# Run-time choice between two and three matmul passes in both feed-forward stages, from the largest low part of the split weights

A Trainium2 kernel in raw Bass, reviewed for correctness before it was run.

## The reference

~~~python
import numpy as np
import jax
import jax.numpy as jnp
def _softmax(x, axis=-1):
    return jax.nn.softmax(x, axis=axis)
def _gelu(x):
    return jax.nn.gelu(x, approximate=True)
def _silu(x):
    return jax.nn.silu(x)
def _sigmoid(x):
    return jax.nn.sigmoid(x)
def _layernorm(x, axis=-1, eps=1e-05):
    m = jnp.mean(x, axis=axis, keepdims=True)
    v = jnp.var(x, axis=axis, keepdims=True)
    return (x - m) / jnp.sqrt(v + eps)
def _scatter_add(tgt, idx, src, axis=0):
    return tgt.at[idx].add(src)
def _segment_sum(src, seg, n):
    return jax.ops.segment_sum(src, seg, n)
kernel_name = 'mk_sandwich_d1_jaxref_r4_cc52a4'
def setup_inputs(seed: int=0):
    np.random.seed(seed)
    _w = jnp.asarray
    def _L0_attn_setup():
        import jax, jax.numpy as jnp
        import numpy as np
        import math
        D_MODEL = 256
        NUM_HEADS = 16
        key = jax.random.key(seed)
        k1, k2, k3 = jax.random.split(key, 3)
        B, S = (2, 512)
        x = jax.random.normal(k1, (B, S, D_MODEL), dtype=jnp.float32)
        W_kqv = jax.random.normal(k2, (D_MODEL, 3 * D_MODEL), dtype=jnp.float32) * (1.0 / math.sqrt(D_MODEL))
        m = jax.random.normal(k3, (NUM_HEADS, 1, 1), dtype=jnp.float32)
        return {'x': x, 'W_kqv': W_kqv, 'm': m}
    _L0_attn_in = _L0_attn_setup()
    def _L0_ffn_setup():
        import jax, jax.numpy as jnp
        import numpy as np
        D_IN, D_HID = (256, 1024)
        def _ternary(key, shape):
            return jax.random.randint(key, shape, -1, 2).astype(jnp.float32)
        def _tlin(x, w, s):
            return jnp.einsum('bsi,oi->bso', x, w) * s
        key = jax.random.key(seed)
        ks = jax.random.split(key, 12)
        inv = lambda fan: 1.0 / np.sqrt(fan).astype(np.float32)
        return {'x': jax.random.normal(ks[0], (4, 512, D_IN), dtype=jnp.float32), 'w1_w': _ternary(ks[1], (D_HID, D_IN)), 'w1_s': jax.random.uniform(ks[2], (D_HID,), dtype=jnp.float32) * inv(D_IN), 'w2_w': _ternary(ks[3], (D_HID, D_IN)), 'w2_s': jax.random.uniform(ks[4], (D_HID,), dtype=jnp.float32) * inv(D_IN), 'h1_w': _ternary(ks[5], (D_HID, D_HID)), 'h1_s': jax.random.uniform(ks[6], (D_HID,), dtype=jnp.float32) * inv(D_HID), 'h2_w': _ternary(ks[7], (D_HID, D_HID)), 'h2_s': jax.random.uniform(ks[8], (D_HID,), dtype=jnp.float32) * inv(D_HID), 'w3_w': _ternary(ks[9], (D_IN, D_HID)), 'w3_s': jax.random.uniform(ks[10], (D_IN,), dtype=jnp.float32) * inv(D_HID)}
    _L0_ffn_in = _L0_ffn_setup()
    _d = {'L0_attn_x': _L0_attn_in['x'], 'L0_attn_W_kqv': _L0_attn_in['W_kqv'], 'L0_attn_m': _L0_attn_in['m'], 'L0_ffn_w1_w': _L0_ffn_in['w1_w'], 'L0_ffn_w1_s': _L0_ffn_in['w1_s'], 'L0_ffn_w2_w': _L0_ffn_in['w2_w'], 'L0_ffn_w2_s': _L0_ffn_in['w2_s'], 'L0_ffn_h1_w': _L0_ffn_in['h1_w'], 'L0_ffn_h1_s': _L0_ffn_in['h1_s'], 'L0_ffn_h2_w': _L0_ffn_in['h2_w'], 'L0_ffn_h2_s': _L0_ffn_in['h2_s'], 'L0_ffn_w3_w': _L0_ffn_in['w3_w'], 'L0_ffn_w3_s': _L0_ffn_in['w3_s']}
    _x0 = _d['L0_attn_x']
    _d['L0_attn_x'] = jax.random.normal(jax.random.fold_in(jax.random.key(seed), 1), (2, 2048, 256), dtype=_x0.dtype)
    del _x0
    return _d
def reference(L0_attn_x, L0_attn_W_kqv, L0_attn_m, L0_ffn_w1_w, L0_ffn_w1_s, L0_ffn_w2_w, L0_ffn_w2_s, L0_ffn_h1_w, L0_ffn_h1_s, L0_ffn_h2_w, L0_ffn_h2_s, L0_ffn_w3_w, L0_ffn_w3_s):
    def _L0_attn_ref(x, W_kqv, m):
        import jax, jax.numpy as jnp
        import numpy as np
        import math
        D_MODEL = 256
        NUM_HEADS = 16
        B, S, D = x.shape
        H = NUM_HEADS
        hd = D // H
        scale = math.sqrt(D)
        kqv = x @ W_kqv
        k, q, v = jnp.split(kqv, 3, axis=-1)
        q = q.reshape(B, S, H, hd)
        k = k.reshape(B, S, H, hd)
        v = v.reshape(B, S, H, hd)
        rel = (jnp.arange(S)[None, :] - jnp.arange(S)[:, None]).astype(x.dtype)
        bias = m[None, :, :, :] * rel[None, None, :, :]
        score = jnp.einsum('bqhd,bkhd->bhqk', q, k) / scale + bias
        causal = jnp.tril(jnp.ones((S, S), dtype=bool))
        score = jnp.where(causal[None, None, :, :], score, -jnp.inf)
        attn = jax.nn.softmax(score, axis=-1)
        out = jnp.einsum('bhqk,bkhd->bqhd', attn, v).reshape(B, S, D)
        return out
    def _L0_ffn_ref(x, w1_w, w1_s, w2_w, w2_s, h1_w, h1_s, h2_w, h2_s, w3_w, w3_s):
        import jax, jax.numpy as jnp
        import numpy as np
        D_IN, D_HID = (256, 1024)
        def _ternary(key, shape):
            return jax.random.randint(key, shape, -1, 2).astype(jnp.float32)
        def _tlin(x, w, s):
            return jnp.einsum('bsi,oi->bso', x, w) * s
        h = jax.nn.silu(_tlin(x, w1_w, w1_s)) * _tlin(x, w2_w, w2_s)
        h = jax.nn.gelu(_tlin(h, h1_w, h1_s), approximate=False)
        h = jax.nn.gelu(_tlin(h, h2_w, h2_s), approximate=False)
        return _tlin(h, w3_w, w3_s)
    x = L0_attn_x
    x = x + _layernorm(_L0_attn_ref(_layernorm(x, axis=-1), L0_attn_W_kqv, L0_attn_m), axis=-1)
    x = x + _layernorm(_L0_ffn_ref(_layernorm(x, axis=-1), L0_ffn_w1_w, L0_ffn_w1_s, L0_ffn_w2_w, L0_ffn_w2_s, L0_ffn_h1_w, L0_ffn_h1_s, L0_ffn_h2_w, L0_ffn_h2_s, L0_ffn_w3_w, L0_ffn_w3_s), axis=-1)
    return x
_drawn_inputs = setup_inputs
def setup_inputs(seed=0):
    import zlib
    import numpy as np
    out = dict(_drawn_inputs(seed))
    spreads = {}
    factors = {}
    for name, (base, spread) in spreads.items():
        noise = np.random.default_rng([zlib.crc32(name.encode()), seed]).standard_normal(out[name].shape)
        drawn = base * np.exp(spread * noise) if base else spread * noise
        out[name] = jnp.asarray(drawn.astype(out[name].dtype))
    for name, factor in factors.items():
        out[name] = (out[name] * factor).astype(out[name].dtype)
    return out
~~~

## The kernel before

This version passed the check below.

Parts that the change does not touch are left out, as marked.

~~~python
import concourse.bass as bass
from concourse import mybir
from contextlib import ExitStack
F32 = mybir.dt.float32
F32R = mybir.dt.float32r
BF16 = mybir.dt.bfloat16
ALU = mybir.AluOpType
ACT = mybir.ActivationFunctionType
AX = mybir.AxisListType
B, S, D = 2, 2048, 256
H = 16
HD = D // H
HID = 1024
P = 128
TB = 512
NT = TB // P
BLOCKS = B * S // TB
QB = S // TB
ST = S // P
DC = D // P
HC = HID // P
GH = 4
HG = H // GH
GROUPS = B * HG
VW = 32
EPS = 1e-5
SCORE_SCALE = 1.0 / D ** 0.5
R_MIX = 3 * HD
R_CUT = R_MIX + 2 * QB
R_ALL = R_CUT + 2
HALF = 64
MASK = -1.0e30
STATS = 3
def layernorm_stats(nc, dve, x_of, st, mv, done, base):
    for t in range(NT):
        last = nc.vector.bn_stats(st[:, t, :], x_of(t))
    last.then_inc(done, 1)
    dve.wait_ge(done, base + 1)
    dve.sem_inc(done, 1)
    for t in range(NT):
        last = nc.vector.bn_aggr(mv[:, t, :], st[:, t, :])
    last.then_inc(done, 1)
def inverse_deviation(nc, pool, mv, tmp, rs, env, done, base):
    nc.gpsimd.tensor_tensor(tmp[:, :], mv[:, :, 1], env["eps"][:, :], ALU.add).then_inc(done, 1)
    pool.wait_ge(done, base + 1)
    nc.gpsimd.tensor_tensor(rs[:, :], tmp[:, :], env["neg_half"][:, :], ALU.pow).then_inc(done, 1)
def stage_projections(nc, env):
    consts, kst, qst, vs = env["consts"], env["kst"], env["qst"], env["vs"]
    x, w_kqv, m = env["x"], env["w_kqv"], env["m"]
    with ExitStack() as ctx:
        def sb(name, shape, dt=F32):
            return ctx.enter_context(nc.sbuf_tensor(f"qkv_{name}", shape, dt))
        def bank(name, shape=(P, TB)):
            return ctx.enter_context(nc.psum_tensor(f"qkv_{name}", list(shape), F32))
        def sem(name):
            return ctx.enter_context(nc.semaphore(f"qkv_{name}"))
# ... lines 57 to 104 left out
        STORES = 2 * 3 * DC + HG
# ... lines 106 to 136 left out
        @block.gpsimd
        def _(pool):
            nc.gpsimd.memset(env["eps"][:, :], EPS)
            nc.gpsimd.memset(env["neg_half"][:, :], -0.5).then_inc(half_done, 1)
            for u in range(2):
                pool.dma_start(xs[u][:, :, :], x_blocks[u]).then_inc(x_in[u], 16)
            pool.wait_ge(half_done, 1)
            def one(g, u, load):
                pool.wait_ge(stats, STATS * g + STATS)
                inverse_deviation(nc, pool, mv[u], tmp[u], rs[u], env, rstd, 2 * g)
                if load:
                    pool.wait_ge(xn_done, g + 1)
                    pool.dma_start(xs[u][:, :, :], x_blocks[g + 2]).then_inc(x_in[u], 16)
            with pool.Fori(0, BLOCKS // 2 - 1) as r:
                for u in range(2):
# ... lines 152 to 155 left out
        def _(dve):
# ... lines 157 to 166 left out
            dve.wait_ge(w_hi_done, 1)
            nc.vector.tensor_tensor(w_lo[:, :, :], w_raw[:, :, :], w_hi[:, :, :].bitcast(F32), ALU.subtract).then_inc(w_lo_done, 1)
            nc.vector.tensor_copy(env["ident_b"][:, :], ident)
            nc.vector.tensor_copy(env["mask_kq"][:, :], consts[:, P:2 * P])
# ... lines 171 to 175 left out
            dve.wait_ge(m_done, 2)
            nc.vector.tensor_scalar(m_a[:, :], sel[:, 0:QB], m_hi[:, :].bitcast(F32), None, ALU.mult).then_inc(m_done, 1)
            dve.wait_ge(m_done, 3)
            nc.vector.scalar_tensor_tensor(m_b[:, :], sel[:, QB:2 * QB], m_lo[:, :], m_a[:, :], ALU.mult, ALU.add).then_inc(m_done, 1)
# ... lines 180 to 184 left out
            def normalise(g, u):
                dve.wait_ge(rstd, 2 * g + 2)
                for t in range(NT):
                    last = nc.vector.tensor_scalar(xn[u][:, t, :], xs[u][:, t, :], mv[u][:, t, 0:1], rs[u][:, t:t + 1],
                                                   ALU.subtract, ALU.mult)
                last.then_inc(xn_done, 1)
            def x_lo(g, u):
                for c in range(DC):
                    dve.wait_ge(xh_done, DC * g + c + 1)
                    nc.vector.tensor_tensor(xl[u][:, c, :], ps_x[c][:, :], xh[u][:, c, :].bitcast(F32), ALU.subtract).then_inc(xl_done, 1)
            def kq_lo(g, u, c):
                dve.wait_ge(kqh_done, 2 * DC * g + c + 1)
# ... lines 197 to 218 left out
        def _(act):
            act.wait_ge(w_in, 64)
            nc.scalar.activation(w_hi[:, :, :], w_raw[:, :, :], ACT.Copy).then_inc(w_hi_done, 1)
            act.wait_ge(v_ones, 2)
            act.sem_inc(v_done, 2)
            def x_hi(g, u):
                for c in range(DC):
                    act.wait_ge(x_t, DC * g + c + 1)
                    nc.scalar.activation(xh[u][:, c, :], ps_x[c][:, :], ACT.Copy).then_inc(xh_done, 1)
            def body(g, u, more):
                act.wait_ge(out_free, g + 1)
                for c in range(2 * DC):
                    act.wait_ge(kq_ps, 2 * DC * g + c + 1)
                    nc.scalar.activation(kqh[u][:, c, :], ps_kq[c][:, :], ACT.Copy,
                                         scale=1.0 if c < DC else SCORE_SCALE).then_inc(kqh_done, 1)
                if more:
                    x_hi(g + 1, 1 - u)
# ... lines 236 to 284 left out
MAX_UNITS = [(t, p, c, e) for t in range(ST) for p in range(GH // 2) for c in range(t // NT + 1) for e in range(2)]
STEPS = [(i, j) for i in range(QB) for j in range(NT * (i + 1))]
PER_STEP = len(MAX_UNITS) // len(STEPS)
LEAD = 80
RING = 3
P_SLOTS = 4
LOADS = 2 * GH + 2
CUTS = 2 * GH
def first_step(i):
    return NT * i * (i + 1) // 2
def max_events(first, last):
    ends = [sum(GH * NT * (i + 1) for i in range(b + 1)) for b in range(QB)]
    out = []
# ... lines 298 to 328 left out
UNITS_PROLOGUE = len(ring_events(prologue_schedule()))
UNITS_GROUP = len(ring_events(group_schedule(True)))
RING_START = RING + (-UNITS_PROLOGUE) % RING
# ... lines 332 to 334 left out
def stage_attention(nc, env):
    kst, qst, vs, att = env["kst"], env["qst"], env["vs"], env["att"]
    with ExitStack() as ctx:
        def sb(name, shape, dt=F32):
            return ctx.enter_context(nc.sbuf_tensor(f"att_{name}", shape, dt))
        def bank(name, shape=(P, TB)):
            return ctx.enter_context(nc.psum_tensor(f"att_{name}", list(shape), F32))
        def sem(name):
            return ctx.enter_context(nc.semaphore(f"att_{name}"))
# ... lines 344 to 407 left out
        def _(act):
            act.sem_inc(exp_done, 2)
            act.sem_inc(o_copied, 1)
            def group(n, u, more):
                for s, (i, j) in enumerate(STEPS):
                    if s == 1 and more:
                        act.wait_ge(pv_done, len(STEPS) * n + P_SLOTS)
                        loads(act, n + 1, 1 - u)
                    skip = max(0, (j - NT * i) * P)
                    for p in range(2):
                        act.wait_ge(scores_ps, 2 * len(STEPS) * n + 2 * s + p + 1)
                        if p == 0:
                            act.wait_ge(pv_done, len(STEPS) * n + s + 1)
                        nc.scalar.activation(probs[s % P_SLOTS][:, 2 * p:2 * p + 2, skip:TB], ps_s[p][:, :, skip:TB],
                                             ACT.Exp).then_inc(exp_done, 1)
# ... lines 423 to 425 left out
            def copy_out(n, i):
                last_step = first_step(i + 1) - 1
                act.wait_ge(pv_done, len(STEPS) * n + last_step + 1 + P_SLOTS)
                nc.scalar.activation(o_t[:, :], ps_o[:, :], ACT.Copy).then_inc(o_copied, 1)
            with act.Fori(0, GROUPS // 2 - 1) as r:
# ... lines 431 to 435 left out
        def _(dve):
# ... lines 437 to 439 left out
            def run(schedule, q0, bank0, n, u):
                q = k = 0
                for what, arg, ahead in schedule:
# ... lines 443 to 445 left out
                    if what == "finish":
                        dve.wait_ge(ring_used, q)
                        nc.vector.tensor_reduce(neg_max[arg % 2][:, 0:GH, :], part_max[:, :, NT * arg:NT * (arg + 1), 0:arg + 1],
                                                op=ALU.max, axis=AX.X, negate=True).then_inc(max_done, 1)
                        continue
                    dve.wait_ge(ring_ps, q + 1)
                    if what == "max":
                        t, p, c, e = arg
                        w = P * (t % NT + 1) if c == t // NT else TB
                        nc.vector.reduce_max(part_max[:, 2 * p + e, t, c:c + 1], ring[bank][:, 0:w], axis=AX.X).then_inc(ring_used, 1)
                    elif what == "cut":
                        nc.vector.tensor_copy(cut_hi[arg % 2][:, :], ring[bank][0:GH * NT, 0:P]).then_inc(cut_part, 1)
# ... lines 458 to 477 left out
        def _(pe):
            pe.sem_inc(pv_done, P_SLOTS)
            pe.wait_ge(ramp_set, 16 * 8)
            def scores(n, u, s):
# ... lines 482 to 485 left out
                for p in range(2):
                    pe.wait_ge(exp_done, 2 * len(STEPS) * n + 2 * s + p + 1)
                    for e in range(2):
                        rows = slice(HALF * e, HALF * e + R_ALL)
# ... lines 490 to 496 left out
            def values(n, u, s):
                i, j = STEPS[s]
                skip = max(0, (j - NT * i) * P)
                pe.wait_ge(exp_done, 2 * len(STEPS) * n + 2 * s + 2 + 2)
                if j == 0:
                    pe.wait_ge(o_copied, QB * n + i + 1)
# ... lines 503 to 528 left out
            def max_unit(bank, arg, u):
# ... lines 530 to 532 left out
                rows = slice(HALF * e, HALF * e + R_CUT)
                last = nc.tensor.matmul(bank[:, 0:w], qs[u][p][rows, t * P:(t + 1) * P],
                                        ks[u][p][rows, c * TB:c * TB + w], start=True, stop=not diagonal)
                if diagonal:
                    last = nc.tensor.matmul(bank[:, w - P:w], env["ident_b"][:, :], env["mask_qk"][:, :], start=False, stop=True)
                return last
            def load_count(n, u):
                return 8 * LOADS * (n - u) + 16 * LOADS
            pe.sem_inc(ring_ps, RING_START)
            pe.wait_ge(loaded[0], 16 * LOADS)
            run(prologue_schedule(), RING_START, RING_START % RING, 0, 0)
            with pe.Fori(0, GROUPS // 2 - 1) as r:
                for u in range(2):
                    run(group_schedule(True), q_of(2 * r + u), 0, 2 * r + u, u)
            run(group_schedule(True), q_of(GROUPS - 2), 0, GROUPS - 2, 0)
            run(group_schedule(False), q_of(GROUPS - 1), 0, GROUPS - 1, 1)
W_PIECE = HID
def weight_piece(src, hi, lo, o, n):
    chunks = src.shape[0] // P
    assert chunks * n == W_PIECE
    return src.rearrange("(c p) n -> p c n", p=P)[:, :, o:o + n], hi[:, :, o:o + n], lo[:, :, o:o + n], chunks
def staged(stage, n, chunks):
    return stage[n % 2][:, :].rearrange("p (c n) -> p c n", c=chunks)
def load_pieces(sp, pieces, stage, w_in, w_lo_done):
    for n, (src, _, _, chunks) in enumerate(pieces):
        if n >= 2:
            sp.wait_ge(w_lo_done, n - 1)
        sp.dma_start(staged(stage, n, chunks), src).then_inc(w_in[n % 2], 16)
def piece_hi(nc, act, pieces, stage, n, w_in, w_hi_done):
    _, hi, _, chunks = pieces[n]
    act.wait_ge(w_in[n % 2], 16 * (n // 2 + 1))
    nc.scalar.activation(hi, staged(stage, n, chunks), ACT.Copy).then_inc(w_hi_done, 1)
def piece_lo(nc, dve, pieces, stage, n, w_hi_done, w_lo_done):
    _, hi, lo, chunks = pieces[n]
    dve.wait_ge(w_hi_done, n + 1)
    nc.vector.tensor_tensor(lo, staged(stage, n, chunks), hi.bitcast(F32), ALU.subtract).then_inc(w_lo_done, 1)
def dense_512(nc, out, w_hi, w_lo, x_hi, x_lo, chunks, o, ready=None):
    n = 0
    for c in range(chunks):
        if ready:
            ready(c)
        for w, xx in ((w_hi, x_hi), (w_hi, x_lo), (w_lo, x_hi)):
            last = nc.tensor.matmul(out, w[:, c, o * P:(o + 1) * P], xx[:, c, :], start=(n == 0), stop=(n == 3 * chunks - 1))
            n += 1
    return last
def stage_ffn_in(nc, env):
    x, att, x1, h2 = env["x"], env["att"], env["x1"], env["h2"]
    with ExitStack() as ctx:
        def sb(name, shape, dt=F32):
            return ctx.enter_context(nc.sbuf_tensor(f"fin_{name}", shape, dt))
        def bank(name, shape=(P, TB)):
            return ctx.enter_context(nc.psum_tensor(f"fin_{name}", list(shape), F32))
        def sem(name):
            return ctx.enter_context(nc.semaphore(f"fin_{name}"))
        ident = env["consts"][:, 0:P]
        w1h, w1l, w2h, w2l = (sb(n, [P, DC, HID], F32R) for n in ("w1h", "w1l", "w2h", "w2l"))
        h1h, h1l = (sb(n, [P, HC, HID], F32R) for n in ("h1h", "h1l"))
        scales = sb("scales", [P, 4, HC])
        xs = sb("xs", [P, NT, D])
        xo = sb("xo", [P, NT, D])
        xn = sb("xn", [P, NT, D])
        st, mv, tmp, rs = sb("st", [P, NT, 6]), sb("mv", [P, NT, 2]), sb("tmp", [P, NT]), sb("rs", [P, NT])
        xh, xl = sb("xh", [P, DC, TB], F32R), sb("xl", [P, DC, TB], F32R)
        gate = [sb(f"gate{n}", [P, TB]) for n in range(2)]
        hf = [sb(f"hf{n}", [P, TB]) for n in range(2)]
        hh, hl = sb("hh", [P, HC, TB], F32R), sb("hl", [P, HC, TB], F32R)
        HALFC = HC // 2
        ho = sb("ho", [P, HALFC, TB])
        ps_x = [bank(f"ps_x{c}") for c in range(DC)]
        ps_1 = [bank(f"ps_1{n}", (P, 2, TB)) for n in range(2)]
        ps_2 = [bank(f"ps_2{n}") for n in range(2)]
        w_in = [sem(f"w_in{n}") for n in range(2)]
        names = ("w_hi_done w_lo_done s_in x_in stats rstd a_done x1_done xn_done x1_out x_t xh_done xl_done l1_ps gate_done "
                 "hf_done hh_done hl_done l2_ps gelu_done h2_out h2_free")
        (w_hi_done, w_lo_done, s_in, x_in, stats, rstd, a_done, x1_done, xn_done, x1_out, x_t, xh_done, xl_done, l1_ps, gate_done,
         hf_done, hh_done, hl_done, l2_ps, gelu_done, h2_out, h2_free) = (sem(n) for n in names.split())
        stage = [sb(f"stage{n}", [P, W_PIECE]) for n in range(2)]
        WIDE = W_PIECE // DC
        pieces = []
        for o in range(0, HID, WIDE):
            pieces += [weight_piece(env["w1"], w1h, w1l, o, WIDE), weight_piece(env["w2"], w2h, w2l, o, WIDE)]
        LAYER1_PIECES = len(pieces)
        pieces += [weight_piece(env["h1"], h1h, h1l, o * P, P) for o in range(HC)]
        block = ctx.enter_context(nc.Block())
        x_blocks = x.rearrange("b (i t p) d -> (b i) p t d", p=P, t=NT)
        LAST = BLOCKS - 1
        @block.sync
        def _(sp):
            sp.dma_start(scales[:, :, :], env["scales"]).then_inc(s_in, 16)
            sp.dma_start(xs[:, :, :], x_blocks[0]).then_inc(x_in, 16)
            load_pieces(sp, pieces, stage, w_in, w_lo_done)
            sp.sem_inc(h2_free, 1)
            sp.wait_ge(x1_done, 1)
            sp.dma_start(x1[0], xo[:, :, :]).then_inc(x1_out, 16)
            sp.dma_start(xs[:, :, :], x_blocks[1]).then_inc(x_in, 16)
            def body(g, last):
# ... lines 629 to 631 left out
                for k in range(2):
                    sp.wait_ge(gelu_done, HC * g + HALFC * (k + 1) + 2)
                    sp.dma_start(h2[g, :, HALFC * k:HALFC * (k + 1), :], ho[:, :, :]).then_inc(h2_out, 16)
                    sp.wait_ge(h2_out, 32 * g + 16 * (k + 1))
                    sp.sem_inc(h2_free, 1)
            with sp.Fori(0, LAST - 1) as g:
                sp.wait_ge(x1_done, g + 2)
                sp.dma_start(xs[:, :, :], x_blocks[g + 2]).then_inc(x_in, 16)
                body(g, False)
            body(LAST - 1, False)
            body(LAST, True)
            sp.wait_ge(x1_out, 16 * BLOCKS)
        @block.gpsimd
        def _(pool):
            with pool.Fori(0, 2 * BLOCKS) as k:
                pool.wait_ge(stats, STATS * k + STATS)
                inverse_deviation(nc, pool, mv, tmp, rs, env, rstd, 2 * k)
        @block.scalar
        def _(act):
            act.wait_ge(s_in, 16)
            act.sem_inc(gelu_done, 2)
            def x_parts(g):
                for c in range(DC):
                    act.wait_ge(x_t, DC * g + c + 1)
                    nc.scalar.activation(xh[:, c, :], ps_x[c][:, :], ACT.Copy).then_inc(xh_done, 1)
            def hidden_hi(g, o):
                act.wait_ge(hf_done, HC * g + o + 3)
                nc.scalar.activation(hh[:, o, :], hf[o % 2][:, :], ACT.Copy).then_inc(hh_done, 1)
            def body(g, last, first=False):
                for o in range(HC):
                    act.wait_ge(l1_ps, HC * g + o + 1)
                    nc.scalar.activation(gate[o % 2][:, :], ps_1[o % 2][:, 0, :], ACT.Silu, scale=scales[:, 0, o:o + 1]).then_inc(gate_done, 1)
                    if o:
                        hidden_hi(g, o - 1)
                    if first:
                        piece_hi(nc, act, pieces, stage, LAYER1_PIECES + o, w_in, w_hi_done)
                hidden_hi(g, HC - 1)
                for o in range(HC):
                    if o % HALFC == 0:
                        act.wait_ge(h2_free, 2 * g + o // HALFC + 1)
                    act.wait_ge(l2_ps, HC * g + o + 1)
                    nc.scalar.activation(ho[:, o % HALFC, :], ps_2[o % 2][:, :], ACT.Gelu, scale=scales[:, 2, o:o + 1]).then_inc(gelu_done, 1)
                    if o == HALFC - 1 and not last:
                        x_parts(g + 1)
            for n in range(LAYER1_PIECES):
                piece_hi(nc, act, pieces, stage, n, w_in, w_hi_done)
            x_parts(0)
            body(0, False, first=True)
            with act.Fori(1, LAST) as g:
                body(g, False)
            body(LAST, True)
        @block.vector
        def _(dve):
            dve.sem_inc(hf_done, 2)
            dve.sem_inc(hl_done, 2)
            def prepare(g, first=False):
                a = att[:, bass.ds(g * NT, NT), :]
                dve.wait_ge(x_in, 16 * g + 16)
                layernorm_stats(nc, dve, lambda t: a[:, t, :], st, mv, stats, 2 * STATS * g)
                dve.wait_ge(rstd, 4 * g + 2)
                for t in range(NT):
                    last = nc.vector.tensor_scalar(xn[:, t, :], a[:, t, :],
                                                   mv[:, t, 0:1], rs[:, t:t + 1], ALU.subtract, ALU.mult)
                last.then_inc(a_done, 1)
                dve.wait_ge(a_done, g + 1)
                if not first:
                    dve.wait_ge(x1_out, 16 * g)
                nc.vector.tensor_tensor(xo[:, :, :], xn[:, :, :], xs[:, :, :], ALU.add).then_inc(x1_done, 1)
                dve.wait_ge(x1_done, g + 1)
                layernorm_stats(nc, dve, lambda t: xo[:, t, :], st, mv, stats, 2 * STATS * g + STATS)
                dve.wait_ge(rstd, 4 * g + 4)
                for t in range(NT):
                    last = nc.vector.tensor_scalar(xn[:, t, :], xo[:, t, :], mv[:, t, 0:1], rs[:, t:t + 1], ALU.subtract, ALU.mult)
                last.then_inc(xn_done, 1)
            def x_parts(g):
                for c in range(DC):
                    dve.wait_ge(xh_done, DC * g + c + 1)
                    nc.vector.tensor_tensor(xl[:, c, :], ps_x[c][:, :], xh[:, c, :].bitcast(F32), ALU.subtract).then_inc(xl_done, 1)
            def hidden_lo(g, o):
                dve.wait_ge(hh_done, HC * g + o + 1)
                nc.vector.tensor_tensor(hl[:, o, :], hf[o % 2][:, :], hh[:, o, :].bitcast(F32), ALU.subtract).then_inc(hl_done, 1)
            def layer1(g, first=False):
                for o in range(HC):
                    dve.wait_ge(gate_done, HC * g + o + 1)
                    dve.wait_ge(hl_done, HC * g + o + 1)
                    nc.vector.scalar_tensor_tensor(hf[o % 2][:, :], ps_1[o % 2][:, 1, :], scales[:, 1, o:o + 1], gate[o % 2][:, :],
                                                   ALU.mult, ALU.mult).then_inc(hf_done, 1)
                    if o:
                        hidden_lo(g, o - 1)
                    if first:
                        piece_lo(nc, dve, pieces, stage, LAYER1_PIECES + o, w_hi_done, w_lo_done)
                hidden_lo(g, HC - 1)
            prepare(0, first=True)
            for n in range(LAYER1_PIECES):
                piece_lo(nc, dve, pieces, stage, n, w_hi_done, w_lo_done)
            x_parts(0)
            layer1(0, first=True)
            prepare(1)
            x_parts(1)
            with dve.Fori(1, LAST) as g:
                layer1(g)
                prepare(g + 1)
                x_parts(g + 1)
            layer1(LAST)
        @block.tensor
        def _(pe):
            def turn(g):
                pe.wait_ge(xn_done, g + 1)
                for c in range(DC):
                    for t in range(NT):
                        last = nc.tensor.transpose(ps_x[c][:, t * P:(t + 1) * P], xn[:, t, c * P:(c + 1) * P], ident)
                    last.then_inc(x_t, 1)
            def body(g, last_block):
                pe.wait_ge(xh_done, DC * g + DC)
                pe.wait_ge(xl_done, DC * g + DC)
                for o in range(HC):
                    pe.wait_ge(w_lo_done, 2 * (o * P // WIDE) + 2)
                    pe.wait_ge(hf_done, HC * g + o + 1)
                    dense_512(nc, ps_1[o % 2][:, 0, :], w1h, w1l, xh, xl, DC, o)
                    dense_512(nc, ps_1[o % 2][:, 1, :], w2h, w2l, xh, xl, DC, o).then_inc(l1_ps, 1)
                for o in range(HC):
                    pe.wait_ge(w_lo_done, LAYER1_PIECES + o + 1)
                    pe.wait_ge(gelu_done, HC * g + o + 1)
                    dense_512(nc, ps_2[o % 2][:, :], h1h, h1l, hh, hl, HC, o,
                              ready=(lambda c: pe.wait_ge(hl_done, HC * g + c + 3)) if o == 0 else None).then_inc(l2_ps, 1)
                    if o == HALFC - 1 and not last_block:
                        turn(g + 1)
            turn(0)
            with pe.Fori(0, LAST) as g:
                body(g, False)
            body(LAST, True)
def stage_ffn_out(nc, env):
    x1, h2, out = env["x1"], env["h2"], env["out"]
    with ExitStack() as ctx:
        def sb(name, shape, dt=F32):
            return ctx.enter_context(nc.sbuf_tensor(f"fout_{name}", shape, dt))
        def bank(name, shape=(P, TB)):
            return ctx.enter_context(nc.psum_tensor(f"fout_{name}", list(shape), F32))
        def sem(name):
            return ctx.enter_context(nc.semaphore(f"fout_{name}"))
        h2h, h2l = (sb(n, [P, HC, HID], F32R) for n in ("h2h", "h2l"))
        w3h, w3l = (sb(n, [P, HC, D], F32R) for n in ("w3h", "w3l"))
        scales = sb("scales2", [P, HC])
        s3 = sb("s3", [P, D])
        hin = sb("hin", [P, HC, TB])
        ah, al = sb("ah", [P, HC, TB], F32R), sb("al", [P, HC, TB], F32R)
        hf = [sb(f"hg{n}", [P, TB]) for n in range(2)]
        bh, bl = sb("bh", [P, HC, TB], F32R), sb("bl", [P, HC, TB], F32R)
        xr = sb("xr", [P, NT, D])
        y = sb("y", [P, NT, D])
        yo = sb("yo", [P, NT, D])
        st, mv, tmp, rs = sb("st", [P, NT, 6]), sb("mv", [P, NT, 2]), sb("tmp", [P, NT]), sb("rs", [P, NT])
        ps_3 = [bank(f"ps_3{n}") for n in range(4)]
        ps_y = [bank(f"ps_y{n}") for n in range(4)]
        w_in = [sem(f"v_in{n}") for n in range(2)]
        names = ("w_hi_done2 w_lo_done2 s_in2 h_in x_in2 stats2 rstd2 ah_done al_done l3_ps gelu_done2 bh_done bl_done "
                 "y_ps y_done n_done o_done out_done")
        (w_hi_done, w_lo_done, s_in, h_in, x_in, stats, rstd, ah_done, al_done, l3_ps, gelu_done, bh_done, bl_done,
         y_ps, y_done, n_done, o_done, out_done) = (sem(n) for n in names.split())
        stage = [sb(f"stage{n}", [P, W_PIECE]) for n in range(2)]
        h_first = [sem(f"h_first{n}") for n in range(HC // 2)]
        pieces = [weight_piece(env["h2w"], h2h, h2l, o * P, P) for o in range(HC)]
        pieces += [weight_piece(env["w3"], w3h, w3l, o * P, P) for o in range(DC)]
        block = ctx.enter_context(nc.Block())
        LAST = BLOCKS - 1
        out_blocks = out.rearrange("b (i t p) d -> (b i) p t d", p=P, t=NT)
        @block.sync
        def _(sp):
            sp.dma_start(scales[:, :], env["scales"][:, 3, :]).then_inc(s_in, 16)
            sp.dma_start(s3[:, :], env["s3"].partition_broadcast(P)).then_inc(s_in, 16)
            for c in range(0, HC, 2):
# ... lines 803 to 805 left out
            def body(g, last):
                if not last:
                    sp.wait_ge(al_done, HC // 2 * g + HC // 2)
                    sp.dma_start(hin[:, :, :], h2[g + 1]).then_inc(h_in, 16)
                sp.wait_ge(o_done, g + 1)
                sp.dma_start(out_blocks[g], yo[:, :, :]).then_inc(out_done, 16)
                if not last:
                    sp.dma_start(xr[:, :, :], x1[g + 1]).then_inc(x_in, 16)
            with sp.Fori(0, LAST) as g:
                body(g, False)
            body(LAST, True)
            sp.wait_ge(out_done, 16 * BLOCKS)
        @block.gpsimd
        def _(pool):
            with pool.Fori(0, BLOCKS) as k:
                pool.wait_ge(stats, STATS * k + STATS)
                inverse_deviation(nc, pool, mv, tmp, rs, env, rstd, 2 * k)
        @block.scalar
        def _(act):
            act.wait_ge(s_in, 32)
            act.sem_inc(gelu_done, 4)
            def split(g, first=False):
                if not first:
                    act.wait_ge(h_in, 16 * g)
                for c in range(0, HC, 2):
                    if first:
                        act.wait_ge(h_first[c // 2], 16)
                    nc.scalar.activation(ah[:, c:c + 2, :], hin[:, c:c + 2, :], ACT.Copy).then_inc(ah_done, 1)
            def body(g, last, first=False):
                for o in range(HC):
                    if first:
                        piece_hi(nc, act, pieces, stage, o + 1, w_in, w_hi_done)
                    act.wait_ge(l3_ps, HC * g + o + 1)
                    act.wait_ge(bl_done, HC * g + o + 1)
                    nc.scalar.activation(hf[o % 2][:, :], ps_3[o % 4][:, :], ACT.Gelu, scale=scales[:, o:o + 1]).then_inc(gelu_done, 1)
                    act.wait_ge(gelu_done, HC * g + o + 5)
                    nc.scalar.activation(bh[:, o, :], hf[o % 2][:, :], ACT.Copy).then_inc(bh_done, 1)
                if first:
                    piece_hi(nc, act, pieces, stage, HC + 1, w_in, w_hi_done)
                if not last:
                    split(g + 1)
            split(0, first=True)
            piece_hi(nc, act, pieces, stage, 0, w_in, w_hi_done)
            body(0, False, first=True)
            with act.Fori(1, LAST) as g:
                body(g, False)
            body(LAST, True)
        @block.vector
        def _(dve):
            dve.sem_inc(bl_done, 2)
            dve.sem_inc(y_done, NT)
            dve.wait_ge(s_in, 32)
            def split(g):
                for c in range(0, HC, 2):
                    dve.wait_ge(ah_done, HC // 2 * g + c // 2 + 1)
                    nc.vector.tensor_tensor(al[:, c:c + 2, :], hin[:, c:c + 2, :], ah[:, c:c + 2, :].bitcast(F32), ALU.subtract).then_inc(al_done, 1)
            def body(g, last_block, first=False):
                for o in range(HC):
                    if first:
                        piece_lo(nc, dve, pieces, stage, o + 1, w_hi_done, w_lo_done)
                    dve.wait_ge(bh_done, HC * g + o + 1)
                    nc.vector.tensor_tensor(bl[:, o, :], hf[o % 2][:, :], bh[:, o, :].bitcast(F32), ALU.subtract).then_inc(bl_done, 1)
                if first:
                    piece_lo(nc, dve, pieces, stage, HC + 1, w_hi_done, w_lo_done)
                if not last_block:
                    split(g + 1)
                for t in range(NT):
                    dve.wait_ge(y_ps, NT * g + t + 1)
                    nc.vector.tensor_tensor(y[:, t, :], ps_y[t][:, 0:D], s3[:, :], ALU.mult).then_inc(y_done, 1)
                dve.wait_ge(y_done, NT * g + 2 * NT)
                layernorm_stats(nc, dve, lambda t: y[:, t, :], st, mv, stats, STATS * g)
                dve.wait_ge(rstd, 2 * g + 2)
                if not first:
                    dve.wait_ge(out_done, 16 * g)
                for t in range(NT):
                    last = nc.vector.tensor_scalar(yo[:, t, :], y[:, t, :], mv[:, t, 0:1], rs[:, t:t + 1], ALU.subtract, ALU.mult)
                last.then_inc(n_done, 1)
                dve.wait_ge(n_done, g + 1)
                dve.wait_ge(x_in, 16 * g + 16)
                nc.vector.tensor_tensor(yo[:, :, :], yo[:, :, :], xr[:, :, :], ALU.add).then_inc(o_done, 1)
            split(0)
            piece_lo(nc, dve, pieces, stage, 0, w_hi_done, w_lo_done)
            body(0, False, first=True)
            with dve.Fori(1, LAST) as g:
                body(g, False)
            body(LAST, True)
        @block.tensor
        def _(pe):
            def body(g):
                for o in range(HC):
                    pe.wait_ge(w_lo_done, o + 1)
                    pe.wait_ge(gelu_done, HC * g + o + 1)
                    dense_512(nc, ps_3[o % 4][:, :], h2h, h2l, ah, al, HC, o,
                              ready=(lambda c: pe.wait_ge(al_done, HC // 2 * g + c // 2 + 1)) if o == 0 else None).then_inc(l3_ps, 1)
                pe.wait_ge(w_lo_done, len(pieces))
                for t in range(NT):
                    pe.wait_ge(y_done, NT * g + t + 1)
                    n = 0
                    for c in range(HC):
                        if t == 0:
                            pe.wait_ge(bl_done, HC * g + c + 3)
                        for a, w in ((bh, w3h), (bl, w3h), (bh, w3l)):
                            last = nc.tensor.matmul(ps_y[t][:, 0:D], a[:, c, t * P:(t + 1) * P], w[:, c, :],
                                                    start=(n == 0), stop=(n == 3 * HC - 1))
                            n += 1
                    last.then_inc(y_ps, 1)
            with pe.Fori(0, BLOCKS) as g:
                body(g)
def build(nc, x, w_kqv, m, w1, w2, h1, h2w, w3, scales, s3, consts_in, ramp_in, out):
    env = dict(x=x, w_kqv=w_kqv, m=m, w1=w1, w2=w2, h1=h1, h2w=h2w, w3=w3, scales=scales, s3=s3, out=out,
               consts_in=consts_in, ramp_in=ramp_in)
    env["kst"] = nc.dram_tensor("kst", [B * H, R_MIX, S], F32).ap()
    env["qst"] = nc.dram_tensor("qst", [B * H, R_CUT, S], F32).ap()
    env["vs"] = nc.dram_tensor("vs", [GROUPS, S, GH * VW], F32).ap()
    env["x1"] = nc.dram_tensor("x1", [BLOCKS, P, NT, D], F32).ap()
    env["h2"] = nc.dram_tensor("h2", [BLOCKS, P, HC, TB], F32).ap()
    with (
        nc.sbuf_tensor("consts", [P, 3 * P + 8], F32) as consts,
        nc.sbuf_tensor("ident_b", [P, P], BF16) as ident_b,
        nc.sbuf_tensor("mask_kq", [P, P], BF16) as mask_kq,
        nc.sbuf_tensor("mask_qk", [P, P], BF16) as mask_qk,
        nc.sbuf_tensor("neg_half", [P, NT], F32) as neg_half,
        nc.sbuf_tensor("eps", [P, NT], F32) as eps,
    ):
        env.update(consts=consts, ident_b=ident_b, mask_kq=mask_kq, mask_qk=mask_qk, neg_half=neg_half, eps=eps)
        with nc.sbuf_tensor("att", [P, BLOCKS * NT, D], F32) as att:
            env["att"] = att
            with nc.sbuf_tensor("ramp", [2 * QB + 2, S], F32) as ramp, nc.sbuf_tensor("ramp_r", [2 * QB + 2, S], F32R) as ramp_r:
# ... lines 934 to 938 left out
def kernel(**inputs):
    import numpy as np
    import concourse.bacc as bacc
    from concourse import mybir as _mybir
    from concourse.bass_utils import run_bass_kernel_spmd
    get = {k.removeprefix("L0_"): np.asarray(v) for k, v in inputs.items()}
# ... lines 945 to 948 left out
    consts[:, 3 * P:] = np.tile(np.eye(8), (P // 8, 1))
# ... lines 950 to 958 left out
    args = [nc.dram_tensor(k, v.shape, _mybir.dt.from_np(v.dtype), kind="ExternalInput").ap() for k, v in arrays.items()]
    args.append(nc.dram_tensor("out_0", (B, S, D), F32, kind="ExternalOutput").ap())
# ... lines 961 to 963 left out
~~~

## The change

Each fp32 product in the feed-forward layers is built from three matmul passes: high×high, high×low activation, and low weight×high activation. For weights that float32r holds exactly, such as ternary ones, the low weight part is zero and the third pass adds nothing. The Vector engine now takes the largest absolute low part of each stage's weights, GpSimd reduces it over the partitions, and the tensor engine loads the result into a register after block 0. It then runs the remaining blocks with two passes if the value is zero and with three otherwise.

~~~diff
--- before.py
+++ after.py
@@ -6,8 +6,9 @@
 BF16 = mybir.dt.bfloat16
 ALU = mybir.AluOpType
 ACT = mybir.ActivationFunctionType
 AX = mybir.AxisListType
+RMAX = bass.bass_isa.ReduceOp.max
 B, S, D = 2, 2048, 256
 H = 16
 HD = D // H
 HID = 1024
@@ -565,15 +566,35 @@
 def piece_lo(nc, dve, pieces, stage, n, w_hi_done, w_lo_done):
     _, hi, lo, chunks = pieces[n]
     dve.wait_ge(w_hi_done, n + 1)
     nc.vector.tensor_tensor(lo, staged(stage, n, chunks), hi.bitcast(F32), ALU.subtract).then_inc(w_lo_done, 1)
-def dense_512(nc, out, w_hi, w_lo, x_hi, x_lo, chunks, o, ready=None):
+def largest_low_part(nc, dve, lows, low_max, done):
+    for k, low in enumerate(lows):
+        last = nc.vector.tensor_reduce(low_max[:, k:k + 1], low[:, :, :].bitcast(F32), op=ALU.max, axis=AX.XY, apply_absolute_value=True)
+    last.then_inc(done, 1)
+    dve.wait_ge(done, 1)
+    nc.vector.reduce_max(low_max[:, len(lows):len(lows) + 1], low_max[:, 0:len(lows)], axis=AX.X).then_inc(done, 1)
+def low_over_partitions(nc, pool, low_max, low_all, done, all_done):
+    n = low_max.shape[1] - 1
+    pool.wait_ge(done, 2)
+    nc.gpsimd.partition_all_reduce(low_all[:, :], low_max[:, n:n + 1], P, RMAX).then_inc(all_done, 1)
+def by_weights(pe, low_all, all_done, blocks):
+    pe.wait_ge(all_done, 1)
+    bits = pe.value_load(low_all[0:1, 0:1].bitcast(mybir.dt.int32), min_val=0, max_val=2 ** 31 - 1)
+    with pe.If(bits == 0):
+        blocks(True)
+    with pe.Else():
+        blocks(False)
+def passes(w_hi, w_lo, x_hi, x_lo, exact):
+    return ((w_hi, x_hi), (w_hi, x_lo)) if exact else ((w_hi, x_hi), (w_hi, x_lo), (w_lo, x_hi))
+def dense_512(nc, out, w_hi, w_lo, x_hi, x_lo, chunks, o, exact, ready=None):
+    pairs = passes(w_hi, w_lo, x_hi, x_lo, exact)
     n = 0
     for c in range(chunks):
         if ready:
             ready(c)
-        for w, xx in ((w_hi, x_hi), (w_hi, x_lo), (w_lo, x_hi)):
-            last = nc.tensor.matmul(out, w[:, c, o * P:(o + 1) * P], xx[:, c, :], start=(n == 0), stop=(n == 3 * chunks - 1))
+        for w, xx in pairs:
+            last = nc.tensor.matmul(out, w[:, c, o * P:(o + 1) * P], xx[:, c, :], start=(n == 0), stop=(n == len(pairs) * chunks - 1))
             n += 1
     return last
 def stage_ffn_in(nc, env):
     x, att, x1, h2 = env["x"], env["att"], env["x1"], env["h2"]
@@ -597,16 +618,17 @@
         hf = [sb(f"hf{n}", [P, TB]) for n in range(2)]
         hh, hl = sb("hh", [P, HC, TB], F32R), sb("hl", [P, HC, TB], F32R)
         HALFC = HC // 2
         ho = sb("ho", [P, HALFC, TB])
+        low_max, low_all = sb("low_max", [P, 4]), sb("low_all", [P, 1])
         ps_x = [bank(f"ps_x{c}") for c in range(DC)]
         ps_1 = [bank(f"ps_1{n}", (P, 2, TB)) for n in range(2)]
         ps_2 = [bank(f"ps_2{n}") for n in range(2)]
         w_in = [sem(f"w_in{n}") for n in range(2)]
         names = ("w_hi_done w_lo_done s_in x_in stats rstd a_done x1_done xn_done x1_out x_t xh_done xl_done l1_ps gate_done "
-                 "hf_done hh_done hl_done l2_ps gelu_done h2_out h2_free")
+                 "hf_done hh_done hl_done l2_ps gelu_done h2_out h2_free low_done low_all_done")
         (w_hi_done, w_lo_done, s_in, x_in, stats, rstd, a_done, x1_done, xn_done, x1_out, x_t, xh_done, xl_done, l1_ps, gate_done,
-         hf_done, hh_done, hl_done, l2_ps, gelu_done, h2_out, h2_free) = (sem(n) for n in names.split())
+         hf_done, hh_done, hl_done, l2_ps, gelu_done, h2_out, h2_free, low_done, low_all_done) = (sem(n) for n in names.split())
         stage = [sb(f"stage{n}", [P, W_PIECE]) for n in range(2)]
         WIDE = W_PIECE // DC
         pieces = []
         for o in range(0, HID, WIDE):
@@ -642,11 +664,15 @@
             body(LAST, True)
             sp.wait_ge(x1_out, 16 * BLOCKS)
         @block.gpsimd
         def _(pool):
-            with pool.Fori(0, 2 * BLOCKS) as k:
-                pool.wait_ge(stats, STATS * k + STATS)
-                inverse_deviation(nc, pool, mv, tmp, rs, env, rstd, 2 * k)
+            def deviations(first, last):
+                with pool.Fori(first, last) as k:
+                    pool.wait_ge(stats, STATS * k + STATS)
+                    inverse_deviation(nc, pool, mv, tmp, rs, env, rstd, 2 * k)
+            deviations(0, 4)
+            low_over_partitions(nc, pool, low_max, low_all, low_done, low_all_done)
+            deviations(4, 2 * BLOCKS)
         @block.scalar
         def _(act):
             act.wait_ge(s_in, 16)
             act.sem_inc(gelu_done, 2)
@@ -727,8 +753,9 @@
             x_parts(0)
             layer1(0, first=True)
             prepare(1)
             x_parts(1)
+            largest_low_part(nc, dve, (w1l, w2l, h1l), low_max, low_done)
             with dve.Fori(1, LAST) as g:
                 layer1(g)
                 prepare(g + 1)
                 x_parts(g + 1)
@@ -740,27 +767,30 @@
                 for c in range(DC):
                     for t in range(NT):
                         last = nc.tensor.transpose(ps_x[c][:, t * P:(t + 1) * P], xn[:, t, c * P:(c + 1) * P], ident)
                     last.then_inc(x_t, 1)
-            def body(g, last_block):
+            def body(g, last_block, exact):
                 pe.wait_ge(xh_done, DC * g + DC)
                 pe.wait_ge(xl_done, DC * g + DC)
                 for o in range(HC):
                     pe.wait_ge(w_lo_done, 2 * (o * P // WIDE) + 2)
                     pe.wait_ge(hf_done, HC * g + o + 1)
-                    dense_512(nc, ps_1[o % 2][:, 0, :], w1h, w1l, xh, xl, DC, o)
-                    dense_512(nc, ps_1[o % 2][:, 1, :], w2h, w2l, xh, xl, DC, o).then_inc(l1_ps, 1)
+                    dense_512(nc, ps_1[o % 2][:, 0, :], w1h, w1l, xh, xl, DC, o, exact)
+                    dense_512(nc, ps_1[o % 2][:, 1, :], w2h, w2l, xh, xl, DC, o, exact).then_inc(l1_ps, 1)
                 for o in range(HC):
                     pe.wait_ge(w_lo_done, LAYER1_PIECES + o + 1)
                     pe.wait_ge(gelu_done, HC * g + o + 1)
-                    dense_512(nc, ps_2[o % 2][:, :], h1h, h1l, hh, hl, HC, o,
+                    dense_512(nc, ps_2[o % 2][:, :], h1h, h1l, hh, hl, HC, o, exact,
                               ready=(lambda c: pe.wait_ge(hl_done, HC * g + c + 3)) if o == 0 else None).then_inc(l2_ps, 1)
                     if o == HALFC - 1 and not last_block:
                         turn(g + 1)
+            def blocks(exact):
+                with pe.Fori(1, LAST) as g:
+                    body(g, False, exact)
+                body(LAST, True, exact)
             turn(0)
-            with pe.Fori(0, LAST) as g:
-                body(g, False)
-            body(LAST, True)
+            body(0, False, False)
+            by_weights(pe, low_all, low_all_done, blocks)
 def stage_ffn_out(nc, env):
     x1, h2, out = env["x1"], env["h2"], env["out"]
     with ExitStack() as ctx:
         def sb(name, shape, dt=F32):
@@ -779,16 +809,17 @@
         bh, bl = sb("bh", [P, HC, TB], F32R), sb("bl", [P, HC, TB], F32R)
         xr = sb("xr", [P, NT, D])
         y = sb("y", [P, NT, D])
         yo = sb("yo", [P, NT, D])
+        low_max, low_all = sb("low_max", [P, 3]), sb("low_all", [P, 1])
         st, mv, tmp, rs = sb("st", [P, NT, 6]), sb("mv", [P, NT, 2]), sb("tmp", [P, NT]), sb("rs", [P, NT])
         ps_3 = [bank(f"ps_3{n}") for n in range(4)]
         ps_y = [bank(f"ps_y{n}") for n in range(4)]
         w_in = [sem(f"v_in{n}") for n in range(2)]
         names = ("w_hi_done2 w_lo_done2 s_in2 h_in x_in2 stats2 rstd2 ah_done al_done l3_ps gelu_done2 bh_done bl_done "
-                 "y_ps y_done n_done o_done out_done")
+                 "y_ps y_done n_done o_done out_done low_done2 low_all_done2")
         (w_hi_done, w_lo_done, s_in, h_in, x_in, stats, rstd, ah_done, al_done, l3_ps, gelu_done, bh_done, bl_done,
-         y_ps, y_done, n_done, o_done, out_done) = (sem(n) for n in names.split())
+         y_ps, y_done, n_done, o_done, out_done, low_done, low_all_done) = (sem(n) for n in names.split())
         stage = [sb(f"stage{n}", [P, W_PIECE]) for n in range(2)]
         h_first = [sem(f"h_first{n}") for n in range(HC // 2)]
         pieces = [weight_piece(env["h2w"], h2h, h2l, o * P, P) for o in range(HC)]
         pieces += [weight_piece(env["w3"], w3h, w3l, o * P, P) for o in range(DC)]
@@ -816,8 +847,9 @@
             body(LAST, True)
             sp.wait_ge(out_done, 16 * BLOCKS)
         @block.gpsimd
         def _(pool):
+            low_over_partitions(nc, pool, low_max, low_all, low_done, low_all_done)
             with pool.Fori(0, BLOCKS) as k:
                 pool.wait_ge(stats, STATS * k + STATS)
                 inverse_deviation(nc, pool, mv, tmp, rs, env, rstd, 2 * k)
         @block.scalar
@@ -868,8 +900,10 @@
                 if first:
                     piece_lo(nc, dve, pieces, stage, HC + 1, w_hi_done, w_lo_done)
                 if not last_block:
                     split(g + 1)
+                if first:
+                    largest_low_part(nc, dve, (h2l, w3l), low_max, low_done)
                 for t in range(NT):
                     dve.wait_ge(y_ps, NT * g + t + 1)
                     nc.vector.tensor_tensor(y[:, t, :], ps_y[t][:, 0:D], s3[:, :], ALU.mult).then_inc(y_done, 1)
                 dve.wait_ge(y_done, NT * g + 2 * NT)
@@ -890,28 +924,32 @@
                 body(g, False)
             body(LAST, True)
         @block.tensor
         def _(pe):
-            def body(g):
+            def body(g, exact):
                 for o in range(HC):
                     pe.wait_ge(w_lo_done, o + 1)
                     pe.wait_ge(gelu_done, HC * g + o + 1)
-                    dense_512(nc, ps_3[o % 4][:, :], h2h, h2l, ah, al, HC, o,
+                    dense_512(nc, ps_3[o % 4][:, :], h2h, h2l, ah, al, HC, o, exact,
                               ready=(lambda c: pe.wait_ge(al_done, HC // 2 * g + c // 2 + 1)) if o == 0 else None).then_inc(l3_ps, 1)
                 pe.wait_ge(w_lo_done, len(pieces))
+                pairs = passes(w3h, w3l, bh, bl, exact)
                 for t in range(NT):
                     pe.wait_ge(y_done, NT * g + t + 1)
                     n = 0
                     for c in range(HC):
                         if t == 0:
                             pe.wait_ge(bl_done, HC * g + c + 3)
-                        for a, w in ((bh, w3h), (bl, w3h), (bh, w3l)):
+                        for w, a in pairs:
                             last = nc.tensor.matmul(ps_y[t][:, 0:D], a[:, c, t * P:(t + 1) * P], w[:, c, :],
-                                                    start=(n == 0), stop=(n == 3 * HC - 1))
+                                                    start=(n == 0), stop=(n == len(pairs) * HC - 1))
                             n += 1
                     last.then_inc(y_ps, 1)
-            with pe.Fori(0, BLOCKS) as g:
-                body(g)
+            def blocks(exact):
+                with pe.Fori(1, BLOCKS) as g:
+                    body(g, exact)
+            body(0, False)
+            by_weights(pe, low_all, low_all_done, blocks)
 def build(nc, x, w_kqv, m, w1, w2, h1, h2w, w3, scales, s3, consts_in, ramp_in, out):
     env = dict(x=x, w_kqv=w_kqv, m=m, w1=w1, w2=w2, h1=h1, h2w=h2w, w3=w3, scales=scales, s3=s3, out=out,
                consts_in=consts_in, ramp_in=ramp_in)
     env["kst"] = nc.dram_tensor("kst", [B * H, R_MIX, S], F32).ap()
~~~

## The check

The check is the build for the chip, then a run in the instruction-level simulator with its race detector on. The run must end, and the outputs must be finite and agree with the reference within bounds. The ways it can end:

A. it passes
B. a data race: two accesses to the same memory (SBUF, PSUM or DRAM) that nothing orders, a PSUM bank conflict among them
C. a semaphore race: a wait that different increments can meet, or an increment or clear that is not ordered with a wait and can change what the wait sees
D. deadlock or hang: instructions wait on each other for ever, whether the build finds the cycle, the simulator stops, or the run times out
E. NaN or inf turns up in an output or on the way
F. wrong values: finite, but they differ from the reference by more than the check allows
G. a read of memory that was never written or still holds another tile's data, or an access out of bounds
H. the build refuses the kernel: no space, an operand or instruction that the hardware rules do not allow, or a check of the builder such as low-precision accumulation
I. the chip stops the program with an error

## The review, before the run

**Vector reading its own low parts: the main risk.** `largest_low_part` opens with `tensor_reduce` over `low[:, :, :]`, which the same engine wrote in `piece_lo`. It has no wait on `w_lo_done`. Its only wait, `dve.wait_ge(done, 1)`, protects `low_max`. The Trainium skill's VectorE page says the pipeline drain does not make a same-engine read-after-write safe. It also reports that one intervening Vector op removed the stale read on the chip. A detector that accepts only semaphore order gives no credit for that distance. The question is whether another chain covers each call.

- `stage_ffn_in`: the last `piece_lo` is in `layer1(0, first=True)`. `prepare(1)` follows and waits on `stats`, which a later Vector `bn_stats` increments. With in-order completion, which `layernorm_stats` already relies on, w1l, w2l and h1l are finished. This call is covered.
- `stage_ffn_out`, `h2l` (pieces 0 to 7): Vector waits `bh_done` 8. ACT reaches that after `l3_ps` 8, and PE reaches that after `w_lo_done` 8. This tensor is covered.
- `stage_ffn_out`, `w3l` (pieces 8 and 9): piece 8 is written at o=7 and piece 9 after the loop. `split(1)` then waits only on `ah_done` 5 to 8.
  - ACT produces those after `h_in` 16 and `piece_hi` 9. SP's load of piece 9 waits `w_lo_done` 8, which means pieces 0 to 7. SP's `hin` load waits `al_done` 4, which comes from `split(0)`.
  - ACT's last `bl_done` wait is 8 with 2 pre-counted, so it covers bl(0) to bl(5), all issued before piece 8.
  - PE's `pe.wait_ge(w_lo_done, len(pieces))` does see 10, but nothing flows from it back to Vector before the reduce.

So the `w3l` writes and the `tensor_reduce` that reads them have only program order between them. Four `al` subtracts and the `h2l` reduce stand in between, but no semaphore does. Every visible same-engine dependency on Vector in the passing code has a wait, even the write-after-read in `dve.wait_ge(hl_done, HC * g + o + 1)`. That suggests the detector demands one. A `dve.wait_ge(w_lo_done, len(pieces))` before the reduce would close the gap.

**New buffers.** `low_max` is ordered by `low_done`: the last partial reduce makes 1, the final maximum makes 2, and Pool waits 2. `low_all` goes from Pool to PE under `low_all_done` 1. Both are written before they are read.

**Pool order.** In `stage_ffn_in`, `deviations(0, 4)` serves the two statistics of blocks 0 and 1. The reduction follows, then 4 to 15, which matches Vector's order. In `stage_ffn_out` the reduction comes first, and Vector sends `low_done` before any `stats`. Safe.

**Deadlock.** PE waits on `low_all_done` only after `body(0, ...)`. That body already supplies `turn(1)`, `l3_ps` and `y_ps`, and Vector needs nothing from block 1 before its reduction. No cycle found.

**Trip counts.** `stage_ffn_in` runs block 0, `Fori(1, LAST)`, then LAST. `stage_ffn_out` runs block 0, then `Fori(1, BLOCKS)`. Each is eight blocks, and both branches make the same increments.

**PSUM.** `start` is set at n == 0 and `stop` at `len(pairs) * chunks - 1` or `len(pairs) * HC - 1`, right for either length. The banks are unchanged.

**Numerics.** Ternary values split exactly, so the low part is zero and its absolute maximum has bits 0. Dropping that pass changes no value. Block 0 keeps three passes.

**Space.** `stage_ffn_in` with `att` and the constants comes to about 211,550 bytes per partition, against roughly 212,992 usable. Twenty more bytes fit.

**Builder.** `partition_all_reduce`, `value_load` on PE, and `If`/`Else` around `Fori` are new here. No visible line shows the builder accepting them, which leaves a modest build risk.

The least trusted place is `largest_low_part(nc, dve, (h2l, w3l), low_max, low_done)`.

A 33%, B 50%, C 3%, D 3%, E 1%, F 1%, G 2%, H 6%, I 1%

Forecast: B.

## The result

The version failed with a data race.

~~~text
RaceCondition: Single-core race (core 0)
READ(fout_w3l) without proper synchronization with prior op WRITE(fout_w3l) which is DVE instruction #1980, but this READ is only synchronized with DVE instructions through #1978.
Prior Instruction I-12491 : DVE TensorTensor wait:S[fout_w_hi_done2]>=9 out=[dt.float32r@fout_w3l_set:[[2048, 128], [256, 8], [1, 128]]] in=[dt.float32@fout_stage0_set:[[1024, 128], [1, 1024]], dt.float32@fout_w3h_set:[[2048, 128], [256, 8], [1, 128]]] op=AluOpType.subtract  update:S[fout_w_lo_done2]++1
Current Instruction I-12505 : DVE TensorReduce out=[dt.float32@fout_low_max_set+1:[[3, 128], [1, 1]]] in=[dt.float32@fout_w3l_set:[[2048, 128], [256, 8], [1, 256]]] op=AluOpType.max axis=AxisListType.XY apply_absolute_value=True  update:S[fout_low_done2]++1
~~~

## The repair

A later version passed the same check. Against the failing version:

~~~diff
--- before.py
+++ after.py
@@ -561,19 +561,20 @@
         sp.dma_start(staged(stage, n, chunks), src).then_inc(w_in[n % 2], 16)
 def piece_hi(nc, act, pieces, stage, n, w_in, w_hi_done):
     _, hi, _, chunks = pieces[n]
     act.wait_ge(w_in[n % 2], 16 * (n // 2 + 1))
     nc.scalar.activation(hi, staged(stage, n, chunks), ACT.Copy).then_inc(w_hi_done, 1)
 def piece_lo(nc, dve, pieces, stage, n, w_hi_done, w_lo_done):
     _, hi, lo, chunks = pieces[n]
     dve.wait_ge(w_hi_done, n + 1)
     nc.vector.tensor_tensor(lo, staged(stage, n, chunks), hi.bitcast(F32), ALU.subtract).then_inc(w_lo_done, 1)
-def largest_low_part(nc, dve, lows, low_max, done):
+def largest_low_part(nc, dve, lows, w_lo_done, pieces, low_max, done):
+    dve.wait_ge(w_lo_done, len(pieces))
     for k, low in enumerate(lows):
         last = nc.vector.tensor_reduce(low_max[:, k:k + 1], low[:, :, :].bitcast(F32), op=ALU.max, axis=AX.XY, apply_absolute_value=True)
     last.then_inc(done, 1)
     dve.wait_ge(done, 1)
     nc.vector.reduce_max(low_max[:, len(lows):len(lows) + 1], low_max[:, 0:len(lows)], axis=AX.X).then_inc(done, 1)
 def low_over_partitions(nc, pool, low_max, low_all, done, all_done):
     n = low_max.shape[1] - 1
     pool.wait_ge(done, 2)
     nc.gpsimd.partition_all_reduce(low_all[:, :], low_max[:, n:n + 1], P, RMAX).then_inc(all_done, 1)
@@ -748,19 +749,19 @@
                         piece_lo(nc, dve, pieces, stage, LAYER1_PIECES + o, w_hi_done, w_lo_done)
                 hidden_lo(g, HC - 1)
             prepare(0, first=True)
             for n in range(LAYER1_PIECES):
                 piece_lo(nc, dve, pieces, stage, n, w_hi_done, w_lo_done)
             x_parts(0)
             layer1(0, first=True)
             prepare(1)
             x_parts(1)
-            largest_low_part(nc, dve, (w1l, w2l, h1l), low_max, low_done)
+            largest_low_part(nc, dve, (w1l, w2l, h1l), w_lo_done, pieces, low_max, low_done)
             with dve.Fori(1, LAST) as g:
                 layer1(g)
                 prepare(g + 1)
                 x_parts(g + 1)
             layer1(LAST)
         @block.tensor
         def _(pe):
             def turn(g):
                 pe.wait_ge(xn_done, g + 1)
@@ -896,19 +897,19 @@
                     if first:
                         piece_lo(nc, dve, pieces, stage, o + 1, w_hi_done, w_lo_done)
                     dve.wait_ge(bh_done, HC * g + o + 1)
                     nc.vector.tensor_tensor(bl[:, o, :], hf[o % 2][:, :], bh[:, o, :].bitcast(F32), ALU.subtract).then_inc(bl_done, 1)
                 if first:
                     piece_lo(nc, dve, pieces, stage, HC + 1, w_hi_done, w_lo_done)
                 if not last_block:
                     split(g + 1)
                 if first:
-                    largest_low_part(nc, dve, (h2l, w3l), low_max, low_done)
+                    largest_low_part(nc, dve, (h2l, w3l), w_lo_done, pieces, low_max, low_done)
                 for t in range(NT):
                     dve.wait_ge(y_ps, NT * g + t + 1)
                     nc.vector.tensor_tensor(y[:, t, :], ps_y[t][:, 0:D], s3[:, :], ALU.mult).then_inc(y_done, 1)
                 dve.wait_ge(y_done, NT * g + 2 * NT)
                 layernorm_stats(nc, dve, lambda t: y[:, t, :], st, mv, stats, STATS * g)
                 dve.wait_ge(rstd, 2 * g + 2)
                 if not first:
                     dve.wait_ge(out_done, 16 * g)
                 for t in range(NT):
~~~

## Why

**The fault.** In `stage_ffn_out`, `largest_low_part(nc, dve, (h2l, w3l), low_max, low_done)` makes the Vector engine read `w3l`, which the same engine wrote in `piece_lo`. No wait orders the write before the read. The only wait in the helper, `dve.wait_ge(done, 1)`, comes after the partial reduces and protects `low_max`.

**Which write.** The prior instruction waits `S[fout_w_hi_done2]>=9`. `piece_lo` waits `n + 1`, so n is 8. Its output is `w3l` with 128 of 256 columns from offset 0. That is the first of the two `w3` pieces, written at o=7 by `piece_lo(nc, dve, pieces, stage, o + 1, w_hi_done, w_lo_done)` in `body(0, False, first=True)`.

**The path to the read.** After that write the Vector code holds:

- the wait on `bh_done` and the `bl` subtract for o=7;
- the wait on `w_hi_done` and `piece_lo` 9;
- `split(1)`, which is four waits and four subtracts;
- the reduce of `h2l`, then the reduce of `w3l`.

Counted with each wait as one entry, the last of these is 14 after the write. I-12491 and I-12505 are 14 apart.

**Why the order stops at #1978.** With only engine instructions counted, piece 8 is #1980, the `bl` subtract of o=6 is #1979, and `piece_lo` 7 is #1978.

`piece_lo` 7 brings `w_lo_done` to 8. PE waits for 8 before its o=7 product, which gives `l3_ps` 8. ACT then gives `bh_done` 8, and Vector waits for that. SP's wait before loading piece 9 is also `w_lo_done` 8, so it reaches no further.

`split(1)` waits on `ah_done` 5 to 8. ACT issues those after its last `bl_done` wait of 8, which with 2 pre-counted covers the `bl` subtracts of o=0 to 5. PE's `pe.wait_ge(w_lo_done, len(pieces))` does see 10, but its result returns to Vector only through `y_ps`, which Vector awaits after the reduces.

This also explains why the reduce of `h2l`, pieces 0 to 7, was not reported. By the same chain piece 9 is unordered too; the tool named only piece 8.

**The repair.** The line that removes the fault is `dve.wait_ge(w_lo_done, len(pieces))` at the head of `largest_low_part`. In `stage_ffn_out` there are HC + DC = 8 + 2 = 10 pieces. Every `piece_lo` increments `w_lo_done` once, and all ten stand earlier in Vector's code. The wait is therefore reachable and passes only when both `w3l` pieces have completed. It is a cure, since the increment belongs to the writing instruction itself.

The changed signature and the two calls only carry `w_lo_done` and `pieces` to that line. In `stage_ffn_in` the wait is for 4 + 8 = 12. That call was already covered, because `prepare(1)` waits on `stats` increments made by later Vector instructions, and the run reported nothing there. The wait is redundant there.

The run-time branch, the pass counts and the GpSimd reduction are unchanged in the repair, and that version passed. They have nothing to do with the failure.

**What is not settled.** A repair that waits only in `stage_ffn_out` should be enough; not run. Which branch PE took is not shown.

## On a chip

The Trainium skill's VectorE page says the drain between Vector operations does not make a same-engine read-after-write safe, but also that one intervening Vector operation removed the stale reads it measured; here seven Vector operations follow the reported write and five follow piece 9, so harm is unlikely, though nothing shown rules it out. By the code, a stale read could only choose the wrong branch: if the ternary weights split exactly, as the change relies on, both branches give the same values, while other weights could lose a pass they need. No chip run is shown.

## The review in hindsight

The review was right, in letter and in place. The deciding step was to follow each tensor in the two calls to the last semaphore value that returns to Vector before the reduce. That chain stops at `w_lo_done` 8, so `h2l` is covered and pieces 8 and 9 of `w3l` are not; the tool's #1978 and #1980 agree with it. The wait it proposed is the one the repair added.

Its one weakness was to leave 33% on a pass. It rested its view of the detector on surrounding code and called it a suggestion. The helper under review follows the same pattern, though as code not yet run it could not show what the detector demands: `dve.wait_ge(done, 1)` stands between a Vector write of `low_max` and the Vector read of it, a same-engine read-after-write with a wait of its own. The reads of `low` above it had none.

## What to carry to other kernels

When a change adds a new reader on the engine that also wrote the data, look for a semaphore wait between them; program order on one engine and several operations in between did not satisfy the race detector. If no direct wait exists, compute the highest count that comes back through other engines, or through a wait on an increment that a later compute instruction of the same engine makes (not a bare `sem_inc`), and compare it with the last write, tensor by tensor and call by call. A helper used in two stages can be covered in one by unrelated waits and bare in the other, so put the wait on the writer's full count inside the helper, after checking that at every call all of those increments come earlier.
